# A change to a kernel

A Trainium2 kernel in raw Bass. Each change is traced through the code before it is run; then its result is given, and at the end why.

## The inputs

The reference program's inputs, by name, type and shape:

~~~text
x: float32 [16, 128, 256]
ctx_1024: float32 [16, 128, 256]
L0_xattn_w_q: float32 [256, 256]
L0_xattn_w_kv: float32 [256, 32]
L0_xattn_w_concat: float32 [256, 256]
L0_ffn_attn_nw: float32 [256]
L0_ffn_attn_nb: float32 [256]
L0_ffn_wg: float32 [256, 8]
L0_ffn_inter_w: float32 [8, 256, 1024]
L0_ffn_inter_b: float32 [8, 1024]
L0_ffn_output_w: float32 [8, 1024, 256]
L0_ffn_output_b: float32 [8, 256]
L0_ffn_res_inter_w: float32 [256, 1024]
L0_ffn_res_inter_b: float32 [1024]
L0_ffn_res_output_w: float32 [1024, 256]
L0_ffn_res_output_b: float32 [256]
L0_ffn_res_coef: float32 [256, 2]
~~~

## The kernel

This version passes the check below. Parts that the changes do not touch are left out, as marked.

~~~python
import concourse.bass as bass
from concourse import mybir
from contextlib import ExitStack
# ... lines 4 to 9 stand in the diff
    ALU = mybir.AluOpType
    ACT = mybir.ActivationFunctionType
    AX = mybir.AxisListType.X
    P = 128
    NBATCH, L, D = x.shape
    S = NBATCH * L
    DH = w_kv.shape[1] // 2
    NH = D // DH
    E, _, F = inter_w.shape
    KC = D // P
    FC = F // P
    T = 2
    UT = T * P
    U = S // UT
    CAP = -(-S // E)
# ... lines 25 to 27 left out
    KS = REP * DH
    NG = E + 2
    G = 4 * T
# ... lines 31 to 39 stand in the diff
    NVEC = R_NB + KC
    x_v = x.rearrange("(u t) p d -> u p t d", t=T)
# ... lines 42 to 45 left out
    disp = nc.dram_tensor("dispatched", [E * CAP + S, ROW], f32).ap()
# ... lines 47 to 50 left out
    AT0 = {
        "load": [-77.76], "ln1": [-59.31], "xn": [-52.55], "ctxT": [-55.73], "xT": [-54.86], "kv": [-39.85],
# ... lines 53 to 61 stand in the diff
    }
    AT1 = {
        "load": [-99.55], "ln1": [-62.36], "xn": [-50.95], "ctxT": [-42.13], "xT": [-38.36], "kv": [-40.31],
# ... lines 65 to 73 stand in the diff
    }
    AT = {
        "load": [-76.7], "ln1": [-54.8], "xn": [-52.25], "ctxT": [-41.9], "xT": [-40.87], "kv": [-40.43],
# ... lines 77 to 102 stand in the diff
        "core": [0.09], "gw": [0.0], "kv": [1.06], "ln1": [2.16], "ln2": [0.0], "xn": [2.09], "bias": [0.0],
        "down": [-1.44], "qlast": [0.0],
# ... lines 105 to 109 left out
    LOADS = {
        "late": [-70.79], "vec": [-39.4], "zero": [-46.04, -45.13, -6.03, -0.66],
        "weights": [0.5, 14.17, 15.87, 27.03, 27.11],
# ... lines 113 to 120 stand in the diff
        steps.append((time, len(steps), step))
    add(-200, "small")
    add(LOADS["late"][0], "late")
    add(LOADS["vec"][0], "vec")
    for u in range(U):
        at = (AT0, AT1, AT)[min(u, 2)]
        for kind in ("load", "ln1", "xn", "ctxT", "xT", "kv", "q", "qrest", "qmid", "qlast", "vt", "oT", "proj", "ln2",
                     "core", "gate", "loc"):
# ... lines 129 to 132 left out
        for i, phase in enumerate(at["qspill"]):
            add(max(OWN[u] + phase, free + 0.1 * (i + 1)), "qspill", u, i)
        for i in range(T):
# ... lines 136 to 142 stand in the diff
        add(weighed, "gw", u)
        add(max(OWN[u + 1] + at["bias"][0], weighed + 0.1), "bias", u)
        for c, phase in enumerate(at["up"]):
            add(OWN[u + 1] + phase, "up", u, c)
        for i, phase in enumerate(at["down"]):
            t, q = divmod(i, 4)
# ... lines 149 to 155 stand in the diff
        add(OWN[U + 1] + EXPERT["first"][0] if e == 0 else own - EXPERT["ein"][0], "ein", e)
        for c, phase in enumerate(EXPERT["up"]):
# ... lines 158 to 165 stand in the diff
    with ExitStack() as ex:
        def sb(name, shape, dt, stack=ex):
            return stack.enter_context(nc.sbuf_tensor(name, shape, dt))
        ident = sb("ident", [P, P], f32)
# ... lines 170 to 188 left out
        oneplus = sb("oneplus", [P, NBATCH], f32)
        mrs = sb("mrs", [P, NBATCH], f32)
# ... lines 191 to 204 stand in the diff
        ge = sb("ge", [P, T, NG], f32)
        gkey = sb("gkey", [P, T, E], f32)
# ... lines 207 to 217 left out
        gw = sb("gw", [P, T], f32)
        gwk = sb("gwk", [P, T], f32)
        att = ex.enter_context(ExitStack())
        ctxs = sb("ctxs", [P, 2, T, D], f32, att)
        xn = sb("xn", [P, T, D], f32, att)
# ... lines 223 to 228 left out
        qres = sb("qres", [P, T, KC, P], f32, att)
        qpart = sb("qpart", [P, 2, 3, T, KC, P], bf16, att)
# ... lines 231 to 255 stand in the diff
            return a[:, :].rearrange("p (m t x) -> p t m x", m=KC, t=T)
        def max_steps(u, i):
            return i if u == 0 else HALVES[0] + u - 1
        def two(a):
            return a[:, :].rearrange("p (k t) -> p k t", k=KC)
# ... lines 261 to 267 stand in the diff
                sems[name] = ex.enter_context(nc.semaphore(name))
            return sems[name]
        RING = {"m": mbank, "s": sbank, "u": ubank, "p": pbank}
        FREED = {
# ... lines 272 to 284 stand in the diff
                return [("m", "vec")]
            if kind in ("ctxT", "xT", "q", "kv", "vt", "M", "oT", "proj", "loc"):
# ... lines 287 to 295 left out
            if kind in ("A", "B"):
                return [("s", kind) + k]
# ... lines 298 to 304 stand in the diff
            for ring, *key in uses(*step):
# ... lines 306 to 313 left out
        def _(sp):
            def small():
# ... lines 316 to 325 left out
            def late():
# ... lines 327 to 335 left out
                sp.dma_start(resb[:, :], res_output_b.partition_broadcast(P)).then_inc(sem("resb_in"), 16)
            def zero(b):
# ... lines 338 to 344 left out
            def load(u):
                sp.wait_ge(sem("ln1_var"), u - 1)
# ... lines 347 to 363 stand in the diff
                if u >= 2:
                    sp.wait_ge(sem(f"stack_in{r}"), 16 * (u // 2))
                row = 0
                for parts in (3, 2, 1):
                    sp.dma_start(dram_k[r, row:row + parts].rearrange("a d t -> d a t"), kpart[:, r, 0:parts, :])\
                      .then_inc(sem(f"k_spill{r}"), 16)
                    row += parts
            def q_spill(u, i):
# ... lines 372 to 379 left out
            def gather(u, i):
# ... lines 381 to 390 left out
            def maxima(u, i):
                sp.wait_ge(sem("m_split"), max_steps(u, i) + 1)
# ... lines 393 to 400 left out
            def expert_in(e):
# ... lines 402 to 417 stand in the diff
                    calls[step[0]](*step[1:])
        @block.gpsimd
        def _(pool):
            done = [0]
            def own(ins):
                done[0] += 1
                ins.then_inc(sem("pool_step"), 1)
                pool.wait_ge(sem("pool_step"), done[0])
            def small():
# ... lines 427 to 487 left out
            def scatter(u):
# ... lines 489 to 499 left out
                if u == 0:
                    pool.wait_ge(sem("disp_zero"), 16 * (E // 2))
# ... lines 502 to 506 left out
            def bias(u):
# ... lines 508 to 510 left out
                for i in range(T * u, T * u + T):
# ... lines 512 to 517 stand in the diff
                    return
# ... lines 519 to 522 left out
                pool.wait_ge(sem("rowid_ready"), e + 1)
                pool.wait_ge(sem("y_ready"), T * e + t + 1)
# ... lines 525 to 527 left out
            def end():
# ... lines 529 to 535 stand in the diff
        @block.tensor
        def _(pe):
            def claim(*key):
                earlier = before_it[key]
                if earlier is not None:
                    name, count = FREED[earlier[0]]
                    pe.wait_ge(sem(name), count(*earlier[1:]))
                return place[key]
            def transposes(dst, src, done):
                for kc in range(KC):
                    for t in range(T):
                        o = kc * UT + t * P
                        last = nc.tensor.transpose(dst[:, o:o + P], src[:, t, kc * P:(kc + 1) * P], ident[:, :])
                last.then_inc(sem(done), 1)
            def product(dst, w, v):
                for kc in range(len(w)):
                    last = nc.tensor.matmul(dst, w[kc], v[kc], start=(kc == 0), stop=(kc == len(w) - 1))
                return last
            def chunks(a, cols=slice(None)):
                return [a[:, kc, cols] for kc in range(KC)]
# ... lines 556 to 588 left out
            def score_max(u, g):
# ... lines 590 to 595 left out
                for i in range(4):
                    last = nc.tensor.matmul(b[:, i * P:(i + 1) * P], qstack[0:KS, r, t, 4 * (g % HG) + i, :],
                                            kstack[0:KS, r, bs], start=True, stop=True)
                last.then_inc(sem("a_done"), 1)
            def max_rows(u, i):
                b = claim("M", u, i)
                if HALVES[u] == 1:
                    pe.wait_ge(sem("a_read"), G * (u + 1))
                    nc.tensor.transpose(b[0:T * NH, 0:P], smax[:, :, :].rearrange("p t h -> p (t h)"),
                                        ident[:, :]).then_inc(sem("m_done"), 1)
                else:
                    pe.wait_ge(sem("a_read"), G * u + HG * (i + 1))
                    nc.tensor.transpose(b[0:NH, 0:P], smax[:, i, :], ident[:, :]).then_inc(sem("m_done"), 1)
            def scores_T(u, g):
# ... lines 610 to 614 left out
                b = claim("B", u, g)
# ... lines 616 to 638 stand in the diff
                    pe.wait_ge(sem("wc_in"), 16)
                b = claim("proj", u)
                pe.wait_ge(sem("oT_copied"), u + 1)
                for t in range(T):
                    last = product(b[:, t * D:(t + 1) * D], chunks(oT_s, slice(t * P, (t + 1) * P)), chunks(wc))
                last.then_inc(sem("proj_done"), 1)
            def cT(u):
# ... lines 646 to 648 left out
            def lg(u):
# ... lines 650 to 652 left out
                pe.wait_ge(sem("ao_ready"), u + 1)
                for t in range(T):
                    last = product(b[:, t * NG:(t + 1) * NG], chunks(ao[:, u % NAO, :, :], slice(t * P, (t + 1) * P)),
                                   chunks(wg_raw))
                last.then_inc(sem("lg_done"), 1)
            def loc(u):
# ... lines 659 to 662 left out
                for t in range(T):
                    o = b[:, t * E:(t + 1) * E]
                    nc.tensor.matmul(o, tri[:, :], onehot[:, t, :], start=True, stop=False)
                    last = nc.tensor.matmul(o, ones[:, :], running[:, T * u + t, :], start=False, stop=True)
                last.then_inc(sem("loc_done"), 1)
# ... lines 668 to 701 stand in the diff
                    calls[step[0]](*step[1:])
        @block.scalar
        def _(act):
            def copy(dst, src, scale=1.0):
                return nc.scalar.activation(dst, src, ACT.Copy, scale=scale)
            def small():
                act.wait_ge(sem("wq_in"), 16)
                for kc in range(KC):
                    copy(wq[:, kc, :].rearrange("p (m d h) -> p m d h", m=KC, d=DH),
                         wq_raw[:, kc, :].rearrange("p (h m d) -> p m d h", m=KC, d=DH)).then_inc(sem("wq_ready"), 1)
# ... lines 712 to 726 left out
                copy(kv32[:, :], place["kv", u][0:64, 0:UT]).then_inc(sem("kv_copied"), 1)
# ... lines 728 to 732 left out
            def q_second(u):
                act.wait_ge(sem("q_resid"), u + 1)
                copy(qpart[:, u % 2, 1, :, :, :], qres[:, :, :, :]).then_inc(sem("q_mid"), 1)
            def max_rows(u, i):
# ... lines 737 to 745 left out
                copy(nmax[0:rows, n % 2, 0, :], place["M", u, i][0:rows, 0:P], -1.0).then_inc(sem("m_hi"), 1)
# ... lines 747 to 759 stand in the diff
                    act.wait_ge(sem("proj_done"), u)
                copy(oT_s[:, :, :], two(place["oT", u])).then_inc(sem("oT_copied"), 1)
            def affine(n):
                act.wait_ge(sem("cT_done"), n + 1)
                if n == 0:
                    act.wait_ge(sem("vec_ready"), 1)
                if n >= NAO:
                    act.wait_ge(sem("up_done"), C2 * (n - NAO + 1))
                    act.wait_ge(sem("lg_done"), min(n - NAO + 1, U))
                for kc in range(KC):
                    ins = nc.scalar.activation(ao[:, n % NAO, kc, :], place["cT", n][:, kc * UT:(kc + 1) * UT],
# ... lines 771 to 776 stand in the diff
                    act.wait_ge(sem("slot_ready"), u)
                nc.scalar.activation(ge[:, :, :], gd[:, u % 2, :, :], ACT.Exp).then_inc(sem("gate_exp"), 1)
            def up(n, c):
                i = C2 * n + c
                act.wait_ge(sem("up_done"), i + 1)
                if n >= 2 and c == 0:
                    act.wait_ge(sem("down_done"), T * (n - 1))
                for j in range(2):
                    f = 2 * c + j
# ... lines 786 to 793 stand in the diff
        @block.vector
        def _(dve):
            V = nc.vector
            done = [0]
            def own(ins):
                done[0] += 1
                ins.then_inc(sem("dve_step"), 1)
                return done[0]
            def after(n):
                dve.wait_ge(sem("dve_step"), n)
# ... lines 804 to 810 stand in the diff
                V.tensor_copy(vecT[:, :], place["vec",][:, 0:NVEC]).then_inc(sem("vec_ready"), 1)
# ... lines 812 to 818 left out
            def ln1(u):
# ... lines 820 to 823 left out
            def norm_x(u):
# ... lines 825 to 834 left out
            def q_rest(u):
# ... lines 836 to 840 left out
            def q_last(u):
# ... lines 842 to 845 left out
                    .then_inc(sem("q_parts"), 1)
# ... lines 847 to 867 stand in the diff
                dve.wait_ge(sem("a_done"), G * u + g + 1)
# ... lines 869 to 871 left out
            def max_rows(u, i):
                n = max_steps(u, i)
                rows = NH if HALVES[u] == T else T * NH
                dve.wait_ge(sem("m_hi"), n + 1)
# ... lines 876 to 892 stand in the diff
                dve.wait_ge(sem("proj_done"), u + 1)
                V.tensor_tensor(xs[:, c, :], xs[:, c, :], place["proj", u][:, :].rearrange("p (t d) -> p t d", t=T),
                                ALU.add).then_inc(sem("x1_ready"), 1)
            def ln2(u):
                c = slice(T * u, T * u + T)
                dve.wait_ge(sem("x1_ready"), u + 1)
# ... lines 899 to 916 left out
                    dve.wait_ge(sem("gate_exp"), u - 1)
# ... lines 918 to 938 left out
            def place_rows(u):
# ... lines 940 to 949 left out
                V.tensor_tensor(slot[:, i:i + T], gs1[:, :], past[:, i:i + T], ALU.add).then_inc(sem("placed"), 1)
            def gate_weight(u):
                if u >= 1:
                    dve.wait_ge(sem("slot_ready"), u)
                dve.wait_ge(sem("gate_exp"), u + 1)
                own(V.reduce_sum(gsum[:, :, 0], ge[:, :, 0:E], AX))
                after(own(V.reduce_sum(gsum[:, :, 1], ge[:, :, E:NG], AX)))
# ... lines 957 to 963 stand in the diff
                dve.wait_ge(sem("down_done"), T * n + t + 1)
                b = place["down", n, t][:, 0:D]
                if n < U:
# ... lines 967 to 969 left out
                    V.scalar_tensor_tensor(out=xs[:, i, :], in0=b, scalar=coef0[:, i:i + 1], in1=xs[:, i, :],
                                           op0=ALU.mult, op1=ALU.add).then_inc(sem("down_read"), 1)
                else:
# ... lines 973 to 987 stand in the diff
_INS = ['x', 'ctx_1024', 'L0_xattn_w_q', 'L0_xattn_w_kv', 'L0_xattn_w_concat', 'L0_ffn_attn_nw', 'L0_ffn_attn_nb',
        'L0_ffn_wg', 'L0_ffn_inter_w', 'L0_ffn_inter_b', 'L0_ffn_output_w', 'L0_ffn_output_b', 'L0_ffn_res_inter_w',
        'L0_ffn_res_inter_b', 'L0_ffn_res_output_w', 'L0_ffn_res_output_b', 'L0_ffn_res_coef']
def kernel(**inputs):
# ... lines 992 to 997 left out
    for name in _INS:
        a = _np.ascontiguousarray(inputs[name])
        arrays[f"in_{name}"] = a
        args.append(nc.dram_tensor(f"in_{name}", a.shape, _mybir.dt.from_np(a.dtype), kind="ExternalInput").ap())
    nb, l, d = inputs['x'].shape
    args.append(nc.dram_tensor("out_rows", (nb * l + 512, d), _mybir.dt.float32, kind="ExternalOutput").ap())
# ... lines 1004 to 1006 left out
~~~

## The check

Each version is built for the chip and then run in the instruction-level simulator with its race detector on. The run must end, and the outputs must be finite and agree with the reference within bounds. A version can fail by a data race, a semaphore race, a deadlock, NaN or inf, wrong values, a read of memory that it has not written, or a refusal by the build. The simulator fills memory that was never written with NaN and refuses most reads of bytes that still belong to an earlier tile.

## Change 1, to the kernel above

~~~diff
--- before.py
+++ after.py
@@ -4,6 +4,7 @@
 def xattn_moe_ffn_kernel(nc, x, ctx, w_q, w_kv, w_c, nw, nb, wg, inter_w, inter_b, output_w, output_b,
                          res_inter_w, res_inter_b, res_output_w, res_output_b, res_coef, out):
     f32 = mybir.dt.float32
+    f32r = mybir.dt.float32r
     bf16 = mybir.dt.bfloat16
     f16 = mybir.dt.float16
     u32 = mybir.dt.uint32
@@ -31,9 +32,10 @@
     HG = NH // 4
     C2 = FC // 2
     NAO = 3
-    NPS = 6
-    VW = 3 * DH + 1
-    SETS = 4
+    HB = 4
+    SETS = 3
+    EIN = 4
+    Q = 4
     SCALE = float(DH) ** -0.5
     ROW = D + 2
     R_RES, R_NW, R_NB = E * FC, E * FC + FC, E * FC + FC + KC
@@ -53,9 +55,8 @@
         "q": [-39.27], "qrest": [-41.07], "qmid": [-36.79], "qlast": [-29.31], "vt": [-38.49],
         "A": [-17.76, -16.51, -16.37, -14.32, -14.04, -10.82, -10.55, -9.8], "M": [-12.87, -8.44],
         "B": [-1.47, -0.38, 0.52, 3.42, 7.22, 7.91, 10.76, 12.78],
-        "low": [-0.31, 3.31, 4.02, 7.46, 8.92, 9.96, 11.29, 12.65],
-        "PV": [4.6, 6.47, 8.23, 10.22, 11.82, 14.03, 15.29, 17.42], "o": [6.72, 9.53, 12.45, 15.99], "oT": [18.92],
-        "proj": [20.34], "ln2": [22.4], "core": [23.87], "gate": [29.59], "loc": [37.82], "gw": [-0.82],
+        "PV": [4.92, 14.28], "part": [6.72, 16.08], "o": [7.12, 16.48], "oT": [17.78],
+        "proj": [18.78], "ln2": [22.4], "core": [23.87], "gate": [29.59], "loc": [37.82], "gw": [-0.82],
         "bias": [12.71], "up": [18.3, 19.06, 22.25, 25.8],
         "down": [-1.64, -0.04, 0.29, 3.04, 5.9, 10.18, 12.69, 12.83], "kspill": [-35.6],
         "qspill": [-36.58, -36.38, -35.75], "gather": [-35.16, -34.04],
@@ -65,9 +66,8 @@
         "q": [-34.66], "qrest": [-39.25], "qmid": [-28.22], "qlast": [-34.73], "vt": [-30.34],
         "A": [-19.69, -17.73, -15.68, -13.84, -13.42, -12.18, -11.91, -11.52], "M": [-10.41, -9.7],
         "B": [-0.63, 1.24, 4.13, 4.57, 7.09, 8.2, 10.89, 12.79],
-        "low": [0.72, 2.0, 3.73, 7.82, 9.64, 10.74, 12.14, 13.85],
-        "PV": [3.94, 5.82, 7.6, 9.61, 12.75, 13.45, 14.73, 17.31], "o": [6.44, 9.98, 13.29, 17.32], "oT": [18.38],
-        "proj": [19.19], "ln2": [21.77], "core": [23.95], "gate": [26.61], "loc": [39.06], "gw": [14.41],
+        "PV": [6.07, 14.29], "part": [7.87, 16.09], "o": [8.27, 16.49], "oT": [17.79],
+        "proj": [18.79], "ln2": [21.77], "core": [23.95], "gate": [26.61], "loc": [39.06], "gw": [14.41],
         "bias": [19.65], "up": [15.33, 16.98, 19.62, 23.21],
         "down": [-0.9, 1.35, 1.75, 5.08, 8.54, 10.31, 13.7, 20.67], "kspill": [-40.66],
         "qspill": [-42.52, -35.18, -34.88], "gather": [-34.05, -30.97],
@@ -77,26 +77,25 @@
         "q": [-38.6], "qrest": [-38.13], "qmid": [-37.44], "qlast": [-34.08], "vt": [-34.97],
         "A": [-16.17, -16.03, -13.98, -13.7, -12.14, -10.48, -10.21, -9.82], "M": [-14.15, -7.57],
         "B": [-0.63, 1.24, 3.97, 4.13, 7.09, 8.2, 10.73, 12.79],
-        "low": [-0.08, 0.18, 3.63, 7.8, 9.64, 10.74, 12.14, 13.57],
-        "PV": [4.11, 5.98, 7.74, 9.73, 12.42, 13.54, 14.8, 17.36], "o": [4.91, 9.92, 13.48, 16.76], "oT": [18.32],
-        "proj": [21.09], "ln2": [21.72], "core": [23.76], "gate": [30.12], "loc": [39.86], "gw": [16.86],
+        "PV": [5.63, 14.29], "part": [7.43, 16.09], "o": [7.83, 16.49], "oT": [17.79],
+        "proj": [18.79], "ln2": [21.72], "core": [23.76], "gate": [30.12], "loc": [39.86], "gw": [16.86],
         "bias": [23.76], "up": [17.62, 19.37, 22.16, 25.97],
         "down": [-0.9, 1.07, 1.42, 4.34, 7.37, 8.31, 11.9, 14.56], "kspill": [-35.58],
         "qspill": [-39.35, -37.87, -37.05], "gather": [-31.09, -28.45],
     }
     EARLY = 0.01
     LAG_PE = {
-        "core": [0.0], "gate": [0.0], "loc": [0.06], "A": [0.0], "B": [0.0], "PV": [0.0], "up": [0.0],
+        "core": [0.0], "gate": [0.0], "loc": [0.06], "A": [0.0], "B": [0.0], "PV": [0.0], "part": [0.0], "up": [0.0],
         "down": [0.0], "oT": [0.0], "proj": [0.0], "M": [0.61], "q": [0.0], "kv": [0.0], "vt": [0.0], "xT": [0.0],
         "ctxT": [0.0], "ein": [0.0],
     }
     LAG_ACT = {
-        "core": [0.0], "gw": [0.0], "B": [0.0], "up": [0.0], "oT": [0.0], "M": [0.0], "q": [0.0], "kv": [0.0],
+        "core": [0.0], "gw": [0.0], "B": [0.0], "PV": [0.0], "up": [0.0], "oT": [0.0], "M": [0.0], "q": [0.0], "kv": [0.0],
         "xT": [-0.1], "ctxT": [0.0], "qmid": [0.18], "ein": [-1.35],
     }
     LAG_DVE = {
-        "core": [0.0], "gate": [0.53], "loc": [0.0], "A": [0.0], "gw": [0.0], "low": [0.0], "o": [0.0],
-        "proj": [-1.14], "M": [-0.17], "vt": [0.0], "ln1": [0.0], "ln2": [0.0], "down": [0.0], "ein": [0.06],
+        "core": [0.0], "gate": [0.53], "loc": [0.0], "A": [0.0], "gw": [0.0], "o": [0.0],
+        "proj": [0.0], "M": [-0.17], "vt": [0.0], "ln1": [0.0], "ln2": [0.0], "down": [0.0], "ein": [0.06],
         "qrest": [-0.39],
     }
     LAG_POOL = {
@@ -113,8 +112,9 @@
     }
     HALVES = [T] + [1] * (U - 1)
     EXPERT = {
-        "period": 17.22, "up": [-2.35, 2.53, 4.67, 9.02],
-        "down": [17.16, 18.79, 20.45, 21.34, 23.58, 25.85, 26.32, 28.49], "ein": [9.47], "first": [-3.51],
+        "period": 12.0, "up": [0.0, 1.45, 2.9, 4.35], "down": [17.9, 18.6, 19.3, 20.0, 20.7, 21.4, 22.1, 22.8],
+        "ein": [4.0], "first": [-3.51], "ws1": [-17.0, -15.0, -13.0, -11.0], "ws2": [0.2, 2.2, 4.2, 6.2],
+        "w1load": [6.5], "w2load": [23.9],
     }
     steps = []
     def add(time, *step):
@@ -136,7 +136,7 @@
             add(max(OWN[u] + at["gather"][i], free + 0.5 + 0.1 * i), "gather", u, i)
         for i in range(T - HALVES[u], T):
             add(OWN[u] + at["M"][i], "M", u, i + HALVES[u] - T)
-        for kind in ("A", "B", "low", "PV", "o"):
+        for kind in ("A", "B", "PV", "part", "o"):
             for i, phase in enumerate(at[kind]):
                 add(OWN[u] + phase, kind, u, i)
         weighed = max(OWN[u + 1] + at["gw"][0] if u + 1 < U else 0, OWN[u] + at["loc"][0] + 0.1)
@@ -149,7 +149,7 @@
             add(OWN[u + 1] + PERIOD + (phase if u >= 2 else at["down"][4 * t] + EARLY * q), "down", u, t, q)
     for b in range(E // 2):
         add(LOADS["zero"][b], "zero", b)
-    for e, (own, phase) in enumerate(zip((0, 3, 4, U - 1, U - 1), LOADS["weights"])):
+    for e, (own, phase) in enumerate(zip((0, 3, 4, U - 1), LOADS["weights"])):
         add(OWN[own] + phase, "wload", e - 1)
     for e in range(E):
         own = OWN[U + 1] + EXPERT["period"] * (e + 1)
@@ -158,8 +158,12 @@
             add(own + phase, "up", U + e, c)
         for i, phase in enumerate(EXPERT["down"]):
             add(own + phase, "down", U + e, i // 4, i % 4)
+        for kind in ("ws1", "ws2"):
+            for q, phase in enumerate(EXPERT[kind]):
+                add(own + phase, kind, e, q)
         if e + SETS < E:
-            add(own + EXPERT["period"] + 12.5, "wload", e + SETS)
+            for kind in ("w1load", "w2load"):
+                add(own + EXPERT[kind][0], kind, e + SETS)
     add(1e6, "end")
     def order(lag):
         return [step for _, _, step in sorted((place + lag.get(step[0], [0.0])[0], n, step) for place, n, step in steps)]
@@ -191,14 +195,20 @@
         coef0 = sb("coef0", [P, NBATCH], f32)
         slot = sb("slot", [P, NBATCH], u32)
         core = sb("core", [P, 2, T, ROW], f32)
-        ao = sb("ao", [P, NAO, KC, UT], f32)
-        h = sb("h", [P, 2, FC, UT], f32)
+        first = ex.enter_context(ExitStack())
+        ao = sb("ao", [P, NAO, KC, UT], f32, first)
+        h = sb("h", [P, 2, FC, UT], f32, first)
+        w1e = [sb(f"w1e{i}", [P, KC, F], f32, first) for i in range(2)]
+        w2e = [sb(f"w2e{i}", [P, FC, D], f32, first) for i in range(2)]
+        first.close()
+        aol = sb("aol", [P, NAO, KC, UT], f32r)
+        hl = sb("hl", [P, 2, FC, UT], f32r)
+        w1l = [sb(f"w1l{i}", [P, KC, F], f32r) for i in range(2)]
+        w2l = [sb(f"w2l{i}", [P, FC, D], f32r) for i in range(2)]
         yrow = sb("yrow", [P, 2, T, D], f32)
         ytmp = sb("ytmp", [P, T, D], f32)
         w1r = sb("w1r", [P, KC, F], f32)
         w2r = sb("w2r", [P, FC, D], f32)
-        w1e = [sb(f"w1e{i}", [P, KC, F], f32) for i in range(2)]
-        w2e = [sb(f"w2e{i}", [P, FC, D], f32) for i in range(2)]
         wg_raw = sb("wg_raw", [P, KC, NG], f32)
         gmax = sb("gmax", [P, T, 2], f32)
         gd = sb("gd", [P, 2, T, NG], f32)
@@ -231,25 +241,34 @@
         kv32 = sb("kv32", [64, UT], f32, att)
         kres = sb("kres", [DH, UT], f32, att)
         kpart = sb("kpart", [DH, 2, 3, UT], bf16, att)
-        vparts = sb("vparts", [P, 3, T, VW], bf16, att)
-        vres = sb("vres", [P, T, DH], f32, att)
+        vone = sb("vone", [P, 3, T, 32], f32, att)
         qstack = sb("qstack", [KS + 2, 2, T, NH, P], bf16, att)
         kstack = sb("kstack", [KS + 2, 2, UT], bf16, att)
         smax = sb("smax", [P, T, NH], f32, att)
         nmax = sb("nmax", [T * NH, 2, 2, P], bf16, att)
-        p32 = sb("p32", [P, 2, 4, P], f32, att)
-        p_hi = sb("p_hi", [P, NPS, 4, P], f16, att)
-        p_lo = sb("p_lo", [P, NPS, 4, P], f16, att)
-        o_rec = sb("o_rec", [P, 2, NH // 2], f32, att)
-        o_sum = sb("o_sum", [P, 2, NH // 2, DH], f32, att)
+        p32 = sb("p32", [P, 2, HB, HB, P], f32, att)
+        o_raw = sb("o_raw", [P, 2, HB, P], f32, att)
+        o_rec = sb("o_rec", [P, HB, HB], f32, att)
         o_rows = sb("o_rows", [P, T, D], f32, att)
         oT_s = sb("oT", [P, KC, UT], f32, att)
         att.close()
-        w1e += [sb(f"w1e{i}", [P, KC, F], f32) for i in range(2, SETS)]
-        w2e += [sb(f"w2e{i}", [P, FC, D], f32) for i in range(2, SETS)]
-        drow = sb("drow", [P, E, T, ROW], f32)
+        last = ex.enter_context(ExitStack())
+        w1e += [sb(f"w1e{i}", [P, KC, F], f32, last) for i in range(2, SETS)]
+        w2e += [sb(f"w2e{i}", [P, FC, D], f32, last) for i in range(2, SETS)]
+        last.close()
+        for i in range(2, SETS):
+            w1l.append(sb(f"w1l{i}", [P, KC, F], f32r))
+        for i in range(2, SETS):
+            w2l.append(sb(f"w2l{i}", [P, FC, D], f32r))
+        w1h = [sb(f"w1h{i}", [P, KC, F], f32r) for i in range(2)]
+        w2h = [sb(f"w2h{i}", [P, FC, D], f32r) for i in range(2)]
+        hh = sb("hh", [P, 2, FC, UT], f32r)
+        aoh = sb("aoh", [P, 2, KC, UT], f32r)
+        drow = sb("drow", [P, EIN, T, ROW], f32)
         rowid = sb("rowid", [P, E, T], u32)
-        outb = sb("outb", [P, E, D], f32)
+        outb = sb("outb", [P, EIN, D], f32)
+        def quarter(w, q):
+            return w[:, :, :].rearrange("p k f -> p (k f)")[:, 512 * q:512 * q + 512]
         def weights(n):
             return (w1r, w2r) if n < U else (w1e[(n - U) % SETS], w2e[(n - U) % SETS])
         def by_batch(a):
@@ -261,7 +280,7 @@
         mbank = [ex.enter_context(nc.psum_tensor(f"mbank{i}", [P, 512], f32)) for i in range(2)]
         sbank = [ex.enter_context(nc.psum_tensor(f"sbank{i}", [P, 512], f32)) for i in range(2)]
         ubank = [ex.enter_context(nc.psum_tensor(f"ubank{i}", [P, 2, UT], f32)) for i in range(2)]
-        pbank = [ex.enter_context(nc.psum_tensor(f"pbank{i}", [P, NH // 2, 64], f32)) for i in range(2)]
+        pbank = [ex.enter_context(nc.psum_tensor(f"pbank{i}", [P, HB, P], f32)) for i in range(2)]
         sems = {}
         def sem(name):
             if name not in sems:
@@ -272,13 +291,13 @@
             "vec": ("vec_ready", lambda: 1),
             "ctxT": ("ctx_copied", lambda u: u + 1), "xT": ("x_copied", lambda u: u + 1),
             "q": ("q_resid", lambda u: u + 1), "kv": ("kv_copied", lambda u: u + 1),
-            "vt": ("v_resid", lambda u: u + 1), "M": ("m_split", lambda u, i: max_steps(u, i) + 1),
+            "vt": ("v_ready", lambda u: u + 1), "M": ("m_split", lambda u, i: max_steps(u, i) + 1),
             "oT": ("oT_copied", lambda u: u + 1), "proj": ("x1_ready", lambda u: u + 1),
             "cT": ("ao_ready", lambda n: n + 1), "lg": ("gate_read", lambda u: u + 1),
             "loc": ("loc_read", lambda u: u + 1), "down": ("down_read", lambda n, t: T * n + t + 1),
             "A": ("a_read", lambda u, g: G * u + g + 1), "B": ("b_exp", lambda u, g: G * u + g + 1),
             "up": ("gelu_done", lambda n, c: 2 * (C2 * n + c + 1)),
-            "PV": ("o_summed", lambda u, b: G // 2 * u + b + 1),
+            "PV": ("o_copied", lambda u, t: T * u + t + 1), "part": ("o_ready", lambda u, t: T * u + t + 1),
         }
         def uses(kind, *k):
             if kind == "vec":
@@ -298,7 +317,9 @@
             if kind == "up":
                 return [("u", "up") + k]
             if kind == "PV":
-                return [("p", "PV", k[0], k[1] // 2)] if k[1] % 2 == 0 else []
+                return [("p", "PV") + k]
+            if kind == "part":
+                return [("p", "part") + k]
             return []
         place, before_it, held = {}, {}, {ring: [] for ring in RING}
         for step in order(LAG_PE):
@@ -347,17 +368,23 @@
                 sp.dma_start(xs[:, T * u:T * u + T, :], x_v[u]).then_inc(sem(f"x_in{u % 2}"), 16)
                 sp.wait_ge(sem("ctxT_done"), u - 1)
                 sp.dma_start(ctxs[:, u % 2, :, :], ctx_v[u]).then_inc(sem(f"ctx_in{u % 2}"), 16)
+            def w1load(e):
+                if e >= SETS:
+                    sp.wait_ge(sem("up_done"), C2 * (U + e - SETS + 1))
+                w1, src = (w1r, res_inter_w) if e < 0 else (w1e[e % SETS], inter_w[e])
+                sp.dma_start(w1[:, :, :], src.rearrange("(k p) f -> p k f", p=P))\
+                  .then_inc(sem("w1r_in" if e < 0 else f"w1e_in{e % SETS}"), 16)
+            def w2load(e):
+                if e >= SETS:
+                    sp.wait_ge(sem("down_done"), T * (U + e - SETS + 1))
+                w2, src = (w2r, res_output_w) if e < 0 else (w2e[e % SETS], output_w[e])
+                sp.dma_start(w2[:, :, :], src.rearrange("(c p) d -> p c d", p=P))\
+                  .then_inc(sem("w2r_in" if e < 0 else f"w2e_in{e % SETS}"), 16)
             def wload(e):
                 if e == 2:
                     sp.wait_ge(sem("x1_ready"), U)
-                if e >= SETS:
-                    sp.wait_ge(sem("down_done"), T * (U + e - SETS + 1))
-                w1, w2 = weights(U + e if e >= 0 else 0)
-                src1 = res_inter_w if e < 0 else inter_w[e]
-                src2 = res_output_w if e < 0 else output_w[e]
-                came = sem("wr_in" if e < 0 else f"we_in{e % SETS}")
-                sp.dma_start(w1[:, :, :], src1.rearrange("(k p) f -> p k f", p=P)).then_inc(came, 16)
-                sp.dma_start(w2[:, :, :], src2.rearrange("(c p) d -> p c d", p=P)).then_inc(came, 16)
+                w1load(e)
+                w2load(e)
             def k_spill(u):
                 r = u % 2
                 sp.wait_ge(sem("k_parts"), u + 1)
@@ -402,16 +429,18 @@
                 if e == 0:
                     for r in range(2):
                         sp.wait_ge(sem(f"disp_in{r}"), 16 * T * U // 2)
-                sp.dma_start(drow[:, e, :, :], disp[e * CAP:(e + 1) * CAP, :].rearrange("(t p) d -> p t d", p=P))\
+                if e >= EIN:
+                    sp.wait_ge(sem("y_ready"), T * (e - EIN + 1))
+                sp.dma_start(drow[:, e % EIN, :, :], disp[e * CAP:(e + 1) * CAP, :].rearrange("(t p) d -> p t d", p=P))\
                   .then_inc(sem(f"drow_in{e}"), 16)
-                sp.dma_start(outb[:, e, :], output_b[e].partition_broadcast(P)).then_inc(sem(f"outb_in{e}"), 16)
+                sp.dma_start(outb[:, e % EIN, :], output_b[e].partition_broadcast(P)).then_inc(sem(f"outb_in{e}"), 16)
             def down(n, t, q):
                 if n < U and q == 3:
                     sp.wait_ge(sem("down_read"), T * n + t + 1)
                     sp.dma_start(out_v[T * n + t], xs[:, T * n + t, :]).then_inc(sem("acc_out"), 16)
             def end():
                 sp.wait_ge(sem("acc_out"), 16 * (NBATCH + 1))
-            calls = {"small": small, "late": late, "zero": zero, "load": load, "wload": wload, "kspill": k_spill, "qspill": q_spill, "gather": gather, "M": maxima, "ein": expert_in,
+            calls = {"small": small, "late": late, "zero": zero, "load": load, "wload": wload, "w1load": w1load, "w2load": w2load, "kspill": k_spill, "qspill": q_spill, "gather": gather, "M": maxima, "ein": expert_in,
                      "down": down, "end": end}
             for step in order(LAG_SP):
                 if step[0] in calls:
@@ -512,6 +541,10 @@
                     own(pool.tensor_scalar(rbias[:, :], resb[:, :], coef0[:, i:i + 1], None, ALU.mult))
                     pool.tensor_tensor(xs[:, i, :], xs[:, i, :], rbias[:, :], ALU.add).then_inc(sem("xs_ready"), 1)
                     pool.wait_ge(sem("xs_ready"), i + 1)
+            def split(e, q):
+                pool.wait_ge(sem("w1_high"), Q * e + q + 1)
+                w = quarter(w1e[e % SETS], q)
+                pool.tensor_tensor(quarter(w1l[e % SETS], q), w, quarter(w1h[e % 2], q).bitcast(f32), ALU.subtract).then_inc(sem("w1_low"), 1)
             def down(n, t, q):
                 e = n - U
                 if e < 0 or q < 3:
@@ -529,7 +562,7 @@
                 for t in range(T):
                     pool.wait_ge(sem(f"y_out{t}"), 16 * E)
             calls = {"small": small, "ln1": ln1, "xn": norm_x, "kv": k_parts, "qlast": q_last, "ln2": ln2, "core": residual,
-                     "gw": scatter, "bias": bias, "down": down, "end": end}
+                     "gw": scatter, "bias": bias, "ws1": split, "down": down, "end": end}
             for step in order(LAG_POOL):
                 if step[0] in calls:
                     calls[step[0]](*step[1:])
@@ -616,23 +649,26 @@
                 hs = 4 * (g % HG)
                 nc.tensor.matmul(b[:, :], kstack[:, r, bs], qstack[:, r, t, hs:hs + 4, :], start=True, stop=True)\
                     .then_inc(sem("b_done"), 1)
-            def weigh(u, g):
-                k = G * u + g
-                if g % 2 == 0:
-                    claim("PV", u, g // 2)
-                b = place["PV", u, g // 2]
-                if g == 0:
+            def weigh(u, t):
+                n = T * u + t
+                pe.wait_ge(sem("b_exp"), HB * (n + 1))
+                if t == 0:
                     pe.wait_ge(sem("v_ready"), u + 1)
-                pe.wait_ge(sem("p_lo"), k + 1)
-                v = vparts[:, u % 3, g // HG, :]
-                for i in range(4):
-                    dst = b[:, 4 * (g % 2) + i, 0:VW]
-                    nc.tensor.matmul(dst, p_hi[:, k % NPS, i, :], v, start=True, stop=False)
-                    last = nc.tensor.matmul(dst, p_lo[:, k % NPS, i, :], v, start=False, stop=True)
+                b = claim("PV", u, t)
+                for g in range(HB):
+                    last = nc.tensor.matmul(b[32 * g:32 * g + 32, :, :], vone[:, u % 3, t, :], p32[:, n % 2, g, :, :],
+                                            start=True, stop=True, tile_position=(0, 32 * g))
                 last.then_inc(sem("pv_done"), 1)
+            def o_part(u, t):
+                n = T * u + t
+                b = claim("part", u, t)
+                pe.wait_ge(sem("o_copied"), n + 1)
+                for i in range(HB):
+                    last = nc.tensor.transpose(b[:, i, :], o_raw[:, n % 2, i, :], ident[:, :])
+                last.then_inc(sem("o_turned"), 1)
             def oT(u):
                 b = claim("oT", u)
-                pe.wait_ge(sem("o_ready"), G // 2 * (u + 1))
+                pe.wait_ge(sem("o_ready"), T * (u + 1))
                 transposes(b, o_rows, "oT_done")
             def proj(u):
                 if u == 0:
@@ -668,34 +704,58 @@
             def ein(e):
                 b = claim("cT", U + e)
                 pe.wait_ge(sem(f"drow_in{e}"), 16)
-                transposes(b, drow[:, e, :, 0:D], "cT_done")
+                transposes(b, drow[:, e % EIN, :, 0:D], "cT_done")
             def up(n, c):
                 w1 = weights(n)[0]
-                if c == 0:
-                    pe.wait_ge(sem("ao_ready"), n + 1)
-                    if n == 0:
-                        pe.wait_ge(sem("wr_in"), 32)
-                    if n >= U:
-                        e = n - U
-                        pe.wait_ge(sem(f"we_in{e % SETS}"), 32 * (e // SETS + 1))
-                b = claim("up", n, c)
-                for j in range(2):
-                    f = 2 * c + j
-                    last = product(b[:, j, :], chunks(w1, slice(f * P, (f + 1) * P)), chunks(ao[:, n % NAO, :, :]))
+                if n < U:
+                    if c == 0:
+                        pe.wait_ge(sem("ao_ready"), n + 1)
+                    if n == 0 and c == 0:
+                        pe.wait_ge(sem("w1r_in"), 16)
+                    b = claim("up", n, c)
+                    for j in range(2):
+                        f = 2 * c + j
+                        last = product(b[:, j, :], chunks(w1, slice(f * P, (f + 1) * P)), chunks(ao[:, n % NAO, :, :]))
+                else:
+                    e = n - U
+                    if c == 0:
+                        pe.wait_ge(sem("ao_low"), e + 1)
+                        pe.wait_ge(sem("w1_low"), Q * (e + 1))
+                    b = claim("up", n, c)
+                    for j in range(2):
+                        f = slice((2 * c + j) * P, (2 * c + j + 1) * P)
+                        wh, wl = chunks(w1h[e % 2], f), chunks(w1l[e % SETS], f)
+                        ah, al = chunks(aoh[:, e % 2, :, :]), chunks(aol[:, n % NAO, :, :])
+                        last = product(b[:, j, :], wh + wh + wl, ah + al + ah)
                 last.then_inc(sem("up_done"), 1)
             def down(n, t, q):
                 w2 = weights(n)[1]
+                e = n - U
                 if q == 0:
                     claim("down", n, t)
-                    pe.wait_ge(sem("gelu_done"), FC * (n + 1))
+                    if n < U:
+                        pe.wait_ge(sem("gelu_done"), FC * (n + 1))
+                        if n == 0:
+                            pe.wait_ge(sem("w2r_in"), 16)
+                    else:
+                        pe.wait_ge(sem("w2_low"), Q * (e + 1))
+                if n >= U and t == 0:
+                    pe.wait_ge(sem("h_low"), C2 * e + q + 1)
                 b = place["down", n, t]
                 for f in (2 * q, 2 * q + 1):
-                    last = nc.tensor.matmul(b[:, 0:D], h[:, n % 2, f, t * P:(t + 1) * P], w2[:, f, :],
-                                            start=(f == 0), stop=(f == FC - 1))
+                    if n < U:
+                        last = nc.tensor.matmul(b[:, 0:D], h[:, n % 2, f, t * P:(t + 1) * P], w2[:, f, :],
+                                                start=(f == 0), stop=(f == FC - 1))
+                    else:
+                        hi, lo = hh[:, e % 2, f, t * P:(t + 1) * P], hl[:, n % 2, f, t * P:(t + 1) * P]
+                        wh, wl = w2h[e % 2][:, f, :], w2l[e % SETS][:, f, :]
+                        nc.tensor.matmul(b[:, 0:D], hi, wh, start=(f == 0), stop=False)
+                        nc.tensor.matmul(b[:, 0:D], hi, wl, start=False, stop=False)
+                        last = nc.tensor.matmul(b[:, 0:D], lo, wh, start=False, stop=(f == FC - 1))
                 if q == 3:
                     last.then_inc(sem("down_done"), 1)
             calls = {"vec": vectors, "ctxT": tr_ctx, "xT": tr_x, "kv": kv, "q": q, "vt": vt, "A": score_max,
-                     "M": max_rows, "B": scores_T, "PV": weigh, "oT": oT, "proj": proj, "core": cT, "gate": lg,
+                     "M": max_rows, "B": scores_T, "PV": weigh, "part": o_part, "oT": oT, "proj": proj, "core": cT, "gate": lg,
                      "loc": loc, "ein": ein, "up": up, "down": down}
             for step in order(LAG_PE):
                 if step[0] in calls:
@@ -747,13 +807,17 @@
             def scores_T(u, g):
                 k = G * u + g
                 act.wait_ge(sem("b_done"), k + 1)
-                if k >= 2:
-                    act.wait_ge(sem("p_lo"), k - 1)
-                if k >= NPS:
-                    act.wait_ge(sem("pv_done"), k - NPS + 1)
-                scores = place["B", u, g][:, :].rearrange("p (h t) -> p h t", h=4)
-                nc.scalar.activation(p_hi[:, k % NPS, :, :], scores, ACT.Exp, scale=SCALE).then_inc(sem("p_hi"), 1)
-                nc.scalar.activation(p32[:, k % 2, :, :], scores, ACT.Exp, scale=SCALE).then_inc(sem("b_exp"), 1)
+                if k >= 2 * HB and g % HB == 0:
+                    act.wait_ge(sem("pv_done"), k // HB - 1)
+                scores = place["B", u, g][:, :].rearrange("p (h t) -> p h t", h=HB)
+                nc.scalar.activation(p32[:, (k // HB) % 2, g % HB, :, :], scores, ACT.Exp, scale=SCALE)\
+                    .then_inc(sem("b_exp"), 1)
+            def o_copy(u, t):
+                n = T * u + t
+                act.wait_ge(sem("pv_done"), n + 1)
+                if n >= 2:
+                    act.wait_ge(sem("o_turned"), n - 1)
+                copy(o_raw[:, n % 2, :, :], place["PV", u, t][:, :, :]).then_inc(sem("o_copied"), 1)
             def oT(u):
                 act.wait_ge(sem("oT_done"), u + 1)
                 if u >= 1:
@@ -771,6 +835,19 @@
                                                ACT.Identity, bias=vecT[:, R_NB + kc:R_NB + kc + 1],
                                                scale=vecT[:, R_NW + kc:R_NW + kc + 1])
                 ins.then_inc(sem("ao_ready"), 1)
+                if n >= U:
+                    act.wait_ge(sem("ao_ready"), n + 1)
+                    if n >= U + 2:
+                        act.wait_ge(sem("up_done"), C2 * (n - 1))
+                    copy(aoh[:, n % 2, :, :], ao[:, n % NAO, :, :]).then_inc(sem("ao_high"), 1)
+            def split(e, q):
+                if q == 0:
+                    if e == 0:
+                        act.wait_ge(sem("x1_ready"), U)
+                    act.wait_ge(sem(f"w1e_in{e % SETS}"), 16 * (e // SETS + 1))
+                    if e >= 2:
+                        act.wait_ge(sem("up_done"), C2 * (U + e - 1))
+                copy(quarter(w1h[e % 2], q), quarter(w1e[e % SETS], q)).then_inc(sem("w1_high"), 1)
             def gate_exp(u):
                 act.wait_ge(sem("gate_read"), u + 1)
                 if u >= 1:
@@ -786,8 +863,14 @@
                     col = (R_RES if n < U else (n - U) * FC) + f
                     nc.scalar.activation(h[:, n % 2, f, :], place["up", n, c][:, j, :], ACT.Gelu_apprx_tanh,
                                          bias=vecT[:, col:col + 1]).then_inc(sem("gelu_done"), 1)
+                if n >= U:
+                    if n >= U + 2 and c == 0:
+                        act.wait_ge(sem("down_done"), T * (n - 1))
+                    act.wait_ge(sem("gelu_done"), 2 * (i + 1))
+                    copy(hh[:, n % 2, 2 * c:2 * c + 2, :], h[:, n % 2, 2 * c:2 * c + 2, :]).then_inc(sem("h_high"), 1)
             calls = {"small": small, "ctxT": ctx_copy, "xT": x_copy, "kv": kv_copy, "q": q_first, "qmid": q_second, "M": max_rows, "B": scores_T,
-                     "oT": oT, "core": affine, "ein": lambda e: affine(U + e), "gw": gate_exp, "up": up}
+                     "PV": o_copy, "oT": oT, "core": affine, "ein": lambda e: affine(U + e), "gw": gate_exp, "up": up,
+                     "ws1": split}
             for step in order(LAG_ACT):
                 if step[0] in calls:
                     calls[step[0]](*step[1:])
@@ -804,7 +887,9 @@
             def small():
                 V.memset(wkv[:, :, DH:32], 0.0)
                 V.memset(wkv[:, :, 32 + DH:64], 0.0).then_inc(sem("wkv_zero"), 1)
-                own(V.memset(vparts[:, :, :, 3 * DH:VW], 1.0))
+                V.memset(vone[:, :, :, DH:32], 0.0).then_inc(sem("v_const"), 1)
+                dve.wait_ge(sem("v_const"), 1)
+                V.memset(vone[:, :, :, DH:DH + 1], 1.0).then_inc(sem("v_const"), 1)
                 own(V.memset(kstack[KS:KS + 2, :, :], 1.0))
             def vectors():
                 dve.wait_ge(sem("vec_done"), 1)
@@ -847,21 +932,10 @@
             def vt(u):
                 dve.wait_ge(sem("v_done"), u + 1)
                 if u >= 3:
-                    dve.wait_ge(sem("pv_done"), G * (u - 2))
-                bank = place["vt", u][:, 0:32 * T].rearrange("p (t d) -> p t d", t=T)[:, :, 0:DH]
-                v = vparts[:, u % 3, :, :]
-                after(own(V.tensor_copy(v[:, :, 0:DH], bank)))
-                V.tensor_tensor(vres[:, :, :], bank, v[:, :, 0:DH], ALU.subtract).then_inc(sem("v_resid"), 1)
-                dve.wait_ge(sem("v_resid"), u + 1)
-                after(own(V.tensor_copy(v[:, :, DH:2 * DH], vres[:, :, :])))
-                V.tensor_tensor(v[:, :, 2 * DH:3 * DH], vres[:, :, :], v[:, :, DH:2 * DH], ALU.subtract)\
+                    dve.wait_ge(sem("pv_done"), T * (u - 2))
+                V.tensor_copy(vone[:, u % 3, :, 0:DH],
+                              place["vt", u][:, 0:32 * T].rearrange("p (t d) -> p t d", t=T)[:, :, 0:DH])\
                     .then_inc(sem("v_ready"), 1)
-            def low_part(u, g):
-                k = G * u + g
-                dve.wait_ge(sem("b_exp"), k + 1)
-                dve.wait_ge(sem("p_hi"), k + 1)
-                V.tensor_tensor(p_lo[:, k % NPS, :, :], p32[:, k % 2, :, :], p_hi[:, k % NPS, :, :], ALU.subtract)\
-                    .then_inc(sem("p_lo"), 1)
             def score_max(u, g):
                 if u >= 1 and g == 0:
                     dve.wait_ge(sem("m_done"), max_steps(u, 0))
@@ -876,17 +950,16 @@
                 V.scalar_tensor_tensor(out=nmax[0:rows, n % 2, 1, :], in0=place["M", u, i][0:rows, 0:P], scalar=-1.0,
                                        in1=nmax[0:rows, n % 2, 0, :], op0=ALU.mult, op1=ALU.subtract)\
                     .then_inc(sem("m_split"), 1)
-            def o(u, b):
-                bank, r, t = place["PV", u, b], b % 2, b // 2
-                dve.wait_ge(sem("pv_done"), G * u + 2 * (b + 1))
-                if u >= 1 and b == 0:
+            def o(u, t):
+                n = T * u + t
+                dve.wait_ge(sem("o_turned"), n + 1)
+                if u >= 1 and t == 0:
                     dve.wait_ge(sem("oT_done"), u)
-                own(V.reciprocal(o_rec[:, r, :], bank[:, :, VW - 1]))
-                V.tensor_reduce(o_sum[:, r, :, :], bank[:, :, 0:3 * DH].rearrange("p h (a d) -> p h d a", a=3), AX,
-                                ALU.add).then_inc(sem("o_summed"), 1)
-                dve.wait_ge(sem("o_summed"), G // 2 * u + b + 1)
-                V.tensor_tensor(o_rows[:, t, r * P:(r + 1) * P].rearrange("p (h d) -> p h d", d=DH),
-                                o_sum[:, r, :, :], o_rec[:, r, :].unsqueeze(2).broadcast_to([P, NH // 2, DH]), ALU.mult)\
+                b = place["part", u, t][:, :, :].rearrange("p i (j x) -> p j i x", j=HB)
+                V.reciprocal(o_rec[:, :, :], b[:, :, :, DH]).then_inc(sem("o_root"), 1)
+                dve.wait_ge(sem("o_root"), n + 1)
+                V.tensor_tensor(o_rows[:, t, :].rearrange("p (j i d) -> p j i d", j=HB, i=HB), b[:, :, :, 0:DH],
+                                o_rec[:, :, :].unsqueeze(3).broadcast_to([P, HB, HB, DH]), ALU.mult)\
                     .then_inc(sem("o_ready"), 1)
             def proj(u):
                 c = slice(T * u, T * u + T)
@@ -957,7 +1030,29 @@
                 V.reciprocal(grec[:, :, :], gsum[:, :, :]).then_inc(sem("gate_rec"), 1)
             def rowids(e):
                 dve.wait_ge(sem(f"drow_in{e}"), 16)
-                V.tensor_copy(rowid[:, e, :], drow[:, e, :, D]).then_inc(sem("rowid_ready"), 1)
+                V.tensor_copy(rowid[:, e, :], drow[:, e % EIN, :, D]).then_inc(sem("rowid_ready"), 1)
+                dve.wait_ge(sem("ao_high"), e + 1)
+                a = ao[:, (U + e) % NAO, :, :]
+                V.tensor_tensor(aol[:, (U + e) % NAO, :, :], a, aoh[:, e % 2, :, :].bitcast(f32), ALU.subtract).then_inc(sem("ao_low"), 1)
+            def split(e, q):
+                if q == 0:
+                    if e == 0:
+                        dve.wait_ge(sem("x1_ready"), U)
+                    dve.wait_ge(sem(f"w2e_in{e % SETS}"), 16 * (e // SETS + 1))
+                    if e >= 2:
+                        dve.wait_ge(sem("down_done"), T * (U + e - 1))
+                w = quarter(w2e[e % SETS], q)
+                V.tensor_copy(quarter(w2h[e % 2], q), w).then_inc(sem("w2_high"), 1)
+                dve.wait_ge(sem("w2_high"), Q * e + q + 1)
+                V.tensor_tensor(quarter(w2l[e % SETS], q), w, quarter(w2h[e % 2], q).bitcast(f32), ALU.subtract).then_inc(sem("w2_low"), 1)
+            def up(n, c):
+                if n < U:
+                    return
+                i = C2 * (n - U) + c
+                dve.wait_ge(sem("h_high"), i + 1)
+                a = h[:, n % 2, 2 * c:2 * c + 2, :]
+                V.tensor_tensor(hl[:, n % 2, 2 * c:2 * c + 2, :], a, hh[:, n % 2, 2 * c:2 * c + 2, :].bitcast(f32), ALU.subtract)\
+                    .then_inc(sem("h_low"), 1)
             def down(n, t, q):
                 if q < 3:
                     return
@@ -973,15 +1068,15 @@
                     e = n - U
                     if t == 0:
                         dve.wait_ge(sem(f"outb_in{e}"), 16)
-                    V.tensor_tensor(ytmp[:, t, :], b, outb[:, e, :], ALU.add).then_inc(sem("down_read"), 1)
+                    V.tensor_tensor(ytmp[:, t, :], b, outb[:, e % EIN, :], ALU.add).then_inc(sem("down_read"), 1)
                     dve.wait_ge(sem("down_read"), T * n + t + 1)
                     if e >= 2:
                         dve.wait_ge(sem(f"y_out{t}"), 16 * (e - 1))
-                    V.tensor_scalar(yrow[:, e % 2, t, :], ytmp[:, t, :], drow[:, e, t, D + 1:ROW], None, ALU.mult)\
+                    V.tensor_scalar(yrow[:, e % 2, t, :], ytmp[:, t, :], drow[:, e % EIN, t, D + 1:ROW], None, ALU.mult)\
                         .then_inc(sem("y_ready"), 1)
-            calls = {"small": small, "vec": vectors, "ln1": ln1, "xn": norm_x, "qrest": q_rest, "qlast": q_last, "vt": vt, "A": score_max, "M": max_rows, "low": low_part, "o": o,
+            calls = {"small": small, "vec": vectors, "ln1": ln1, "xn": norm_x, "qrest": q_rest, "qlast": q_last, "vt": vt, "A": score_max, "M": max_rows, "o": o,
                      "proj": proj, "ln2": ln2, "core": normed, "gate": gate, "loc": place_rows, "gw": gate_weight,
-                     "ein": rowids, "down": down}
+                     "ein": rowids, "ws2": split, "up": up, "down": down}
             for step in order(LAG_DVE):
                 if step[0] in calls:
                     calls[step[0]](*step[1:])
~~~

### Trace

1. Inventory, in diff order.
   - `f32r`; constants `HB=4`, `SETS=3`, `EIN=4`, `Q=4`. Step tables: `PV` has two steps per u, `part` is new, `low` is gone; `EXPERT` is retimed with `ws1`, `ws2`, `w1load`, `w2load`.
   - Buffers: `ao`, `h`, `w1e`, `w2e` go in a closed stack and `aol`, `hl`, `w1l`, `w2l` are laid over them. After `att`: a third set, `w1h`, `w2h`, `hh`, `aoh`, smaller `drow`/`outb`. Also `vone`, larger `p32`, `o_raw`.
   - PSUM: `pbank` becomes [P,4,128]; `FREED` and `uses` change for `vt`, `PV`, `part`.
   - SP: split loads and `EIN` slots. Pool: `split`. PE: `weigh`, `o_part`, f32r `up`/`down`. ACT: `o_copy`, high parts, `split`. DVE: `vone`, `o`, low parts, `split`.

2. Shapes. The old `r * P:(r + 1) * P` halves with `KC` chunks and the `pbank` width give D=256, NH=16, DH=16, HG=4, G=8. Four `up` phases give FC=8, F=1024. `LOADS["zero"]` holds four entries for `E // 2`, so E=8; `(t p)` over CAP rows gives CAP=256, S=2048, U=8. `quarter` cuts 2048 columns into 4×512 for both weights. U is even, so ACT's `n % 2` and PE's `e % 2` name the same slots.

3. Do the overlays coincide? Order before `first.close()`: ao, h, w1e0, w1e1, w2e0, w2e1. Order after: aol, hl, w1l0, w1l1, w2l0, w2l1, same sizes. The `last` stack holds w1e2, w2e2, then w1l2, w2l2. Each low part is therefore written in place over its source, element on element. The subtraction reads the same address it writes, and `tensor_tensor` has no two-port mode that splits one tensor, by the Trainium skill's page on VectorE perf modes.

4. PV by hand, u=0, t=0. ACT writes p32[0, g] for g=0..3, `b_exp` reaches 4, PE waits `HB * (n + 1)`=4. Each matmul takes lhsT [128,32] and 512 fp32 columns, into partitions 32g..32g+31 of one bank. Four `start=True` in one bank look like one clearing another. The Trainium skill's PSUM page makes the zero region bank × written quadrants, and each group has its own quadrant, so none is lost. All 128 rows get written: `vone` columns 0..15 by `vt`, 16..31 by the two memsets, ordered by the `v_const` wait. The second memset's own increment is not awaited by PE, but `v_ready` comes from a later DVE instruction, and that queue is strict FIFO.

5. Slots. p32 for n=2: k=16, wait `pv_done` ≥ 16//4−1 = 1, PV n=0 done. For n=15: ≥14, n=13 done. o_raw n=2: `o_turned` ≥1. `vone` u=3: `pv_done` ≥ 2, both PVs of u=0. Each matches its slot count.

6. Ring p: PV0 bank 0, part0 bank 1, PV1 bank 0 after `o_copied`, part1 bank 1 after `o_ready`. Is the single `o_rec` overwritten early? The next reciprocal waits `o_turned` n+2, which follows the claim on `o_ready` n+1, so the earlier multiply has ended. Transposed column j·32+x with head 4j+i lands in `(j i d)`, the old head order. Each DVE instruction takes one PSUM input.

7. Step order for attention, u≥2: B g=3 at 4.13, PV0 5.63, B g=4 7.09, part 7.43, o 7.83; B g=7 12.79, PV1 14.29, o 16.49, oT 17.79, proj 18.79. AT0 and AT1 keep the same order. ACT's `o_copy` sits at the PV time after the four exps. No engine waits for something queued behind it.

8. Expert weights. Let B=OWN[U+1], own(e)=B+12(e+1). w1e0 is reloaded by `w1load(3)` at own(0)+6.5, waiting `up_done` C2·(U+1), i.e. up of expert 0, the last reader of w1l0. `w2load(3)` waits `down_done` T(U+1). w1h for e=2 waits `up_done` C2·(U+1), expert 0; for e=7, C2·(U+6), expert 5. w2h for e=2 waits T(U+1). PE's `w1_low` ≥ 4(e+1) carries Pool's wait on `w1_high`, hence ACT's copy and the load. Exact.

9. Activations. ao n=U+3 waits `up_done` C2·(U+1), so aol of n=U is read out. aoh n=U+2 waits the same count. DVE forms aol after `ao_high`, PE's up waits `ao_low`. For h: `h_high` and `h_low` count C2 per expert from zero; e=0 q=3 waits 4, e=7 q=3 waits 32. h and hh for n=U+2 wait `down_done` T(U+1).

10. Deadlock? DVE `ein(0)` now blocks on `ao_high`. ACT has `ein` at −4.86 and PE at −3.51 relative to B, against −3.45 on DVE; the DVE work that feeds the scatters was already required before `drow_in0`. Expert 2: PE `ein` B+32 ties with down(U,0,3) at B+32; DVE has down 32.00 then ein 32.06. In either PE order both complete without a later DVE step, unless a hidden bank rule intervenes. DVE up(U,0) 12, ws2(0,0) 12.2, up(U,1) 13.45, down(U−1,1,3) 14.56 follow PE's order. ws2(2,0) at own+0.2 needs down of expert 0, ended on PE at own−1.2. ACT ws1(3,0) at 31 needs up(U+1), queued by 28.35. SP's `w2load(3)` at 35.9 follows ein(2) at 32, needed by PE before down(U,1). `LAG_SP` is not printed. No cycle appears.

11. Reuse of `att`. ACT's ws1(0,0) and DVE's ws2(0,0) wait `x1_ready` U, and `wload(2)` waits it too. proj of the last u lies downstream of all attention reads. ACT's `aoh` and `hh` writes follow ws1(0,0) on its queue. `drow` and `outb` loads follow `disp_in`. For e=4, `y_ready` ≥ 2 covers the ein, rowid and scale readers of slot 0.

12. Operands. Both f32r operands of every expert matmul come from instructions writing f32r; `.bitcast(f32)` only reads. The sums wh·ah+wh·al+wl·ah keep the low terms. Pool touches SBUF only. After `att` the tensors grow about 57 KB to 80 KB; the base is partly left out, so no total is formed.

13. Weighing. No printed line leaves a fault. The riskiest access is the in-place low part over a weight slot due for reloading, closed by `up_done` C2·(U+e−SETS+1) and its `down_done` twin. Remaining risk is the builder's view of f32r and column tiles, the unsummed space, and hidden lags. The forecast is a pass.

Verdict before the run: it passes the check (chance of passing: 72 in 100).

### Result

The version passed the check.

## Why change 1 passed

A near version deadlocked:

~~~text
DeadlockException: Deadlock detected!
simulate(): machine quiescent with 13 timeline(s) still parked — deadlock:
  Core 0: DVE waits for PE, PE waits for DVE.
  Core 0: DVE is stuck at I-5085 (TensorCopy, kernel.py:1034): down_done (Sem150) is 17 and must be >= 18. PE I-2651 (Matmult, kernel.py:743) would add 1, but comes 34 instructions after I-2616, where PE is stuck; 14 more instructions would add to it.
  Core 0: PE is stuck at I-2616 (EventSemaphore, just before kernel.py:572): down_read (Sem137) is 16 and must be >= 17. DVE I-5100 (TensorTensor, kernel.py:1060) would add 1, but comes 9 instructions after I-5085, where DVE is stuck; 15 more instructions would add to it.
[cut]
~~~

From that version to this one (the hunks that bear on the fault; 7 others are left out):

~~~diff
--- before.py
+++ after.py
@@ -113,6 +113,7 @@
     HALVES = [T] + [1] * (U - 1)
     EXPERT = {
-        "period": 17.22, "up": [-2.35, 2.53, 4.67, 9.02],
-        "down": [17.16, 18.79, 20.45, 21.34, 23.58, 25.85, 26.32, 28.49], "ein": [9.47], "ws": [-20.0, -17.0, -14.0, -11.0], "first": [-3.51],
+        "period": 12.0, "up": [0.0, 1.45, 2.9, 4.35], "down": [17.9, 18.6, 19.3, 20.0, 20.7, 21.4, 22.1, 22.8],
+        "ein": [4.0], "first": [-3.51], "ws1": [-17.0, -15.0, -13.0, -11.0], "ws2": [0.2, 2.2, 4.2, 6.2],
+        "w1load": [6.5], "w2load": [23.9],
     }
     steps = []
@@ -158,8 +159,10 @@
         for i, phase in enumerate(EXPERT["down"]):
             add(own + phase, "down", U + e, i // 4, i % 4)
-        for q, phase in enumerate(EXPERT["ws"]):
-            add(own + phase, "ws", e, q)
+        for kind in ("ws1", "ws2"):
+            for q, phase in enumerate(EXPERT[kind]):
+                add(own + phase, kind, e, q)
         if e + SETS < E:
-            add(own + EXPERT["period"] + 12.5, "wload", e + SETS)
+            for kind in ("w1load", "w2load"):
+                add(own + EXPERT[kind][0], kind, e + SETS)
     add(1e6, "end")
     def order(lag):
@@ -1028,5 +1039,5 @@
                     if e == 0:
                         dve.wait_ge(sem("x1_ready"), U)
-                    dve.wait_ge(sem(f"we_in{e % SETS}"), 32 * (e // SETS + 1))
+                    dve.wait_ge(sem(f"w2e_in{e % SETS}"), 16 * (e // SETS + 1))
                     if e >= 2:
                         dve.wait_ge(sem("down_done"), T * (U + e - 1))
@@ -1066,5 +1077,5 @@
             calls = {"small": small, "vec": vectors, "ln1": ln1, "xn": norm_x, "qrest": q_rest, "qlast": q_last, "vt": vt, "A": score_max, "M": max_rows, "o": o,
                      "proj": proj, "ln2": ln2, "core": normed, "gate": gate, "loc": place_rows, "gw": gate_weight,
-                     "ein": rowids, "ws": split, "up": up, "down": down}
+                     "ein": rowids, "ws2": split, "up": up, "down": down}
             for step in order(LAG_DVE):
                 if step[0] in calls:
~~~

The easiest place to break was DVE's `dve.wait_ge(sem("down_done"), T * (U + e - 1))`. It parks the in-order DVE queue, and PE may need a DVE read queued behind it.

In the near version the wait parked at 17, needing 18. With U=8 that is e=2, so both tiles of expert 0 must be finished. Let B be `OWN[U + 1]`. Its `ws` stood at own−20 with period 17.22, so B+51.66−20 = B+31.66. DVE's `down` reads for expert 0 stood at B+38.56 and B+45.71, behind it. PE waited for `down_read` 17, the read of tile 0. The stuck PE claim is likely `ein(2)`, at B+42.19 between quarters of tile 1. The 4 transposes, 12 `up` matmuls and 18 `down` matmuls still to come make 34.

This version keeps the wait and moves the step. `ws2` starts at own+0.2 with period 12, so B+36.2 for e=2. The DVE reads are at B+32.0 and B+34.8, and PE's last `down` quarter is also at B+34.8. For every e≥2 that quarter lies at own−1.2. `ws1` waits only on `up_done` for slot reuse: for e=2 it is at B+19, after the last `up` of expert 0 at B+16.35.

The rule comes from the code's step order and the message.

On a chip. No chip run of this version is shown, and a pass in the simulator leaves that open.

The trace in hindsight. Step 10 decided it: "ws2(2,0) at own+0.2 needs down of expert 0, ended on PE at own−1.2". Recounted, that is B+36.2 against B+34.8. It listed DVE's own read at B+32.0 only beside `ein(2)`, and not the one at B+34.8; these reads free the PSUM bank, and the near version had them behind the wait. Step 13 named the in-place weight slot as riskiest; the near run shows that queue order was the nearer danger.

Two details are false, without changing the verdict. Step 5 gives k=16 for n=2, but n=2 begins at k=8, and 8//4−1 is the 1 it states. Step 7's "AT0 and AT1 keep the same order" fails for AT0, where `part` at 6.72 and `o` at 7.12 come before B g=4 at 7.22; each step still follows the ones it needs. The pass settles, for the simulator and the build, the open doubts over f32r, column tiles, space and hidden lags. Step 10 rested on the unprinted `LAG_SP` and bank rule, and step 12 on an unformed space total.

To carry over. When a prefetch or split step that waits on another engine's progress is placed in an in-order queue, check that every step on that queue which this progress needs, such as the read that frees a PSUM bank, is placed before it.
